# A change to a kernel

A Trainium2 kernel in Tile. Each change is traced through the code before it is run; then its result is given, and at the end why.

## The inputs

The reference program's inputs, by name, type and shape:

~~~text
x: float32 [128, 64, 128]
ctx_1024: float32 [128, 64, 128]
mask_Bx1x1xS2_if1: int32 [128, 1, 1, 64]
g_xattn: float32 [2]
g_ffn: float32 [2]
L0_xattn_Wq: float32 [128, 128]
L0_xattn_bq: float32 [128]
L0_xattn_Wk: float32 [128, 128]
L0_xattn_bk: float32 [128]
L0_xattn_Wv: float32 [128, 128]
L0_xattn_bv: float32 [128]
L0_xattn_Wo: float32 [128, 128]
L0_xattn_bo: float32 [128]
L0_ffn_router_w: float32 [8, 128]
L0_ffn_W1: float32 [8, 128, 512]
L0_ffn_b1: float32 [8, 512]
L0_ffn_W2: float32 [8, 512, 128]
L0_ffn_b2: float32 [8, 128]
L1_xattn_Wv: float32 [8, 8]
L1_xattn_Wk: float32 [8, 8]
L1_xattn_Wq: float32 [8, 8]
L1_xattn_Wo: float32 [128, 128]
L1_xattn_bo: float32 [128]
L1_ffn_gate_w: float32 [128, 4]
L1_ffn_gate_b: float32 [4]
L1_ffn_dp_w1: float32 [128, 64]
L1_ffn_dp_b1: float32 [64]
L1_ffn_dp_w2: float32 [64, 1]
L1_ffn_dp_b2: float32 [1]
L1_ffn_ew1: float32 [4, 128, 256]
L1_ffn_eb1: float32 [4, 256]
L1_ffn_ew2: float32 [4, 256, 128]
L1_ffn_eb2: float32 [4, 128]
~~~

## The kernel

This version passes the check below.

~~~python
from contextlib import ExitStack
import concourse.bass as bass
import concourse.tile as tile
from concourse import mybir
from concourse.masks import make_identity
from concourse._compat import with_exitstack
F32 = mybir.dt.float32
I32 = mybir.dt.int32
AF = mybir.ActivationFunctionType
ALU = mybir.AluOpType
AX = mybir.AxisListType
PSUM = bass.MemoryType.PSUM
P = 128
S = 64
H = 16
HD = 8
G = 512
NT = G // P
E0, F0 = 8, 512
E1, F1 = 4, 256
EPS = 1e-5
NEG = -1e20
@with_exitstack
def tile_gated_cross_attention(ctx: ExitStack, tc: tile.TileContext, a: dict, out: bass.AP):
    nc = tc.nc
    x_d = a["x"].rearrange("b s d -> (b s) d")
    c_d = a["ctx_1024"].rearrange("b s d -> (b s) d")
    m_d = a["mask_Bx1x1xS2_if1"].rearrange("b o q s -> b (o q s)")
    o_d = out.rearrange("b s d -> (b s) d")
    n_groups = x_d.shape[0] // G
    const = ctx.enter_context(tc.tile_pool(name="const", bufs=1))
    io = ctx.enter_context(tc.tile_pool(name="io", bufs=3))
    grp = ctx.enter_context(tc.tile_pool(name="grp", bufs=2))
    att = ctx.enter_context(tc.tile_pool(name="att", bufs=3))
    sml = ctx.enter_context(tc.tile_pool(name="sml", bufs=3))
    ps_s = ctx.enter_context(tc.tile_pool(name="ps_s", bufs=2, space=PSUM))
    ps_t = ctx.enter_context(tc.tile_pool(name="ps_t", bufs=1, space=PSUM))
    ps_av = ctx.enter_context(tc.tile_pool(name="ps_av", bufs=2, space=PSUM))
    ps_mm = ctx.enter_context(tc.tile_pool(name="ps_mm", bufs=2, space=PSUM))
    ps_y = ctx.enter_context(tc.tile_pool(name="ps_y", bufs=1, space=PSUM))
    def mm_tile(name):
        return ps_mm.tile([P, G], F32, tag="mm", name=name)
    def load_group(g):
        rows = bass.ts(g, G)
        xt = io.tile([P, NT, P], F32, tag="x", name=f"x_{g}")
        nc.sync.dma_start(out=xt, in_=x_d[rows, :].rearrange("(t p) d -> p t d", p=P))
        ct = io.tile([P, NT, P], F32, tag="c", name=f"c_{g}")
        nc.sync.dma_start(out=ct, in_=c_d[rows, :].rearrange("(t p) d -> p t d", p=P))
        mi = io.tile([P, NT, S], I32, tag="mi", name=f"mi_{g}")
        for j in range(2):
            src = m_d[2 * NT * g : 2 * NT * (g + 1), :].rearrange("(t j) k -> j t k", j=2)[j]
            nc.sync.dma_start(out=mi[S * j : S * (j + 1)], in_=src.partition_broadcast(S))
        return xt, ct, mi
    ident = const.tile([P, P], F32, name="ident")
    make_identity(nc, ident)
    ahead = {0: load_group(0)}
    def column(name, n=P):
        t = const.tile([P, 1], F32, name=f"col_{name}")
        if n < P:
            nc.gpsimd.memset(t, 0.0)
        nc.sync.dma_start(out=t[:n], in_=a[name].rearrange("(p o) -> p o", o=1))
        return t
    def row(name, n=P):
        t = const.tile([P, n], F32, name=f"row_{name}")
        nc.sync.dma_start(out=t, in_=a[name].partition_broadcast(P))
        return t
    def square(name):
        t = const.tile([P, P], F32, name=f"w_{name}")
        nc.sync.dma_start(out=t, in_=a[name])
        return t
    def transposed(src, n, name):
        pt = mm_tile(f"pt_{name}")
        nc.tensor.transpose(pt[:, :n], src, ident[:n, :n])
        t = const.tile([P, n], F32, name=f"tr_{name}")
        nc.vector.tensor_copy(t, pt[:, :n])
        return t
    wq0, wk0, wv0, wo0 = (square(f"L0_xattn_{w}") for w in ("Wq", "Wk", "Wv", "Wo"))
    bq0, bk0 = column("L0_xattn_bq"), column("L0_xattn_bk")
    bv0, bo0 = row("L0_xattn_bv"), row("L0_xattn_bo")
    bo1 = row("L1_xattn_bo")
    gates = const.tile([P, 4], F32, name="gates")
    nc.sync.dma_start(out=gates[:, 0:2], in_=a["g_xattn"].partition_broadcast(P))
    nc.sync.dma_start(out=gates[:, 2:4], in_=a["g_ffn"].partition_broadcast(P))
    tg = const.tile([P, 4], F32, name="tg")
    nc.scalar.activation(tg, gates, AF.Tanh)
    tg_att = (tg[:, 0:1], tg[:, 1:2])
    tg_ffn = (tg[:, 2:3], tg[:, 3:4])
    w1 = const.tile([P, E0, F0], F32, name="w1")
    w2 = const.tile([P, E0, F0 // P, P], F32, name="w2")
    for e in range(E0):
        nc.gpsimd.dma_start(out=w1[:, e, :], in_=a["L0_ffn_W1"][e])
        nc.gpsimd.dma_start(out=w2[:, e], in_=a["L0_ffn_W2"][e].rearrange("(c f) d -> f c d", f=P))
    ew1 = const.tile([P, E1, F1], F32, name="ew1")
    nc.gpsimd.dma_start(out=ew1, in_=a["L1_ffn_ew1"].rearrange("e d f -> d e f"))
    ew2 = const.tile([P, E1, F1 // P, P], F32, name="ew2")
    nc.gpsimd.dma_start(out=ew2, in_=a["L1_ffn_ew2"].rearrange("e (c f) d -> f e c d", f=P))
    own = const.tile([P, H], F32, name="own")
    nc.vector.tensor_reduce(own, ident.rearrange("p (h d) -> p h d", d=HD), AX.X, ALU.add)
    own4 = const.tile([P, 4], F32, name="own4")
    nc.vector.tensor_reduce(own4, own.rearrange("p (q r) -> p r q", r=4), AX.X, ALU.add)
    bk4 = const.tile([P, 4], F32, name="bk4")
    nc.vector.tensor_scalar(bk4, own4, bk0, None, ALU.mult)
    nc.vector.tensor_scalar(bo0, bo0, tg_att[0], None, ALU.mult)
    nc.vector.tensor_scalar(bo1, bo1, tg_att[1], None, ALU.mult)
    mhalf = const.tile([P, NT], F32, name="mhalf")
    nc.gpsimd.memset(mhalf, -0.5)
    before = const.tile([P, E0, E0], F32, name="before")
    nc.gpsimd.memset(before, 0.0)
    for e in range(1, E0):
        nc.gpsimd.memset(before[:, e, 0:e], 1.0)
    rep = const.tile([HD, H, HD], F32, name="rep")
    nc.vector.tensor_copy(rep, ident[0:HD, 0:HD].unsqueeze(1).to_broadcast([HD, H, HD]))
    def block_diagonal(name):
        wt = const.tile([HD, HD], F32, name=f"wt_{name}")
        nc.sync.dma_start(out=wt, in_=a[name].rearrange("e d -> d e"))
        pr = mm_tile(f"pr_{name}")
        nc.tensor.matmul(pr[:, :HD], rep.rearrange("p h d -> p (h d)"), wt, start=True, stop=True)
        pc = const.tile([P, HD], F32, name=f"pc_{name}")
        nc.vector.tensor_copy(pc, pr[:, :HD])
        t = const.tile([P, H, HD], F32, name=f"bd_{name}")
        nc.vector.tensor_tensor(
            t, pc.unsqueeze(1).to_broadcast([P, H, HD]), own.unsqueeze(2).to_broadcast([P, H, HD]), ALU.mult
        )
        return t.rearrange("p h d -> p (h d)")
    wq1, wk1, wv1 = (block_diagonal(f"L1_xattn_{w}") for w in ("Wq", "Wk", "Wv"))
    wo1 = transposed(square("L1_xattn_Wo"), P, "wo1")
    def even_odd(src, name):
        t = const.tile([P, 2, S], F32, name=f"eo_{name}")
        nc.vector.tensor_copy(
            t.rearrange("p j (a d) -> p a j d", d=HD), src.rearrange("p (a j d) -> p a j d", j=2, d=HD)
        )
        return t
    wv0, wv1, bv0 = even_odd(wv0, "wv0"), even_odd(wv1, "wv1"), even_odd(bv0, "bv0")
    def rows_of(name, n, src):
        t = const.tile([n, src.shape[-1]], F32, name=f"rows_{name}")
        nc.sync.dma_start(out=t, in_=src)
        return t
    rw = transposed(rows_of("rw", E0, a["L0_ffn_router_w"]), E0, "rw")
    b1c = transposed(rows_of("b1", E0 * F0 // P, a["L0_ffn_b1"].rearrange("e (c f) -> (e c) f", f=P)), E0 * F0 // P, "b1")
    b2r = rows_of("b2", E0, a["L0_ffn_b2"])
    eb1c = transposed(rows_of("eb1", E1 * F1 // P, a["L1_ffn_eb1"].rearrange("e (c f) -> (e c) f", f=P)), E1 * F1 // P, "eb1")
    eb2r = rows_of("eb2", E1, a["L1_ffn_eb2"])
    gw = const.tile([P, E1], F32, name="gw")
    nc.sync.dma_start(out=gw, in_=a["L1_ffn_gate_w"])
    gb = row("L1_ffn_gate_b", E1)
    dpb2 = row("L1_ffn_dp_b2", 1)
    dpw1 = const.tile([P, P], F32, name="dpw1")
    nc.gpsimd.memset(dpw1, 0.0)
    nc.sync.dma_start(out=dpw1[:, 0 : P // 2], in_=a["L1_ffn_dp_w1"])
    dpb1 = column("L1_ffn_dp_b1", P // 2)
    dpw2 = const.tile([P, 1], F32, name="dpw2")
    nc.gpsimd.memset(dpw2, 0.0)
    nc.sync.dma_start(out=dpw2[0 : P // 2], in_=a["L1_ffn_dp_w2"])
    VW = 2 * (HD + 1)
    vblks = []
    for i in range(4):
        v = const.tile([P, 4, H // 2, VW], F32, name=f"vblk{i}")
        nc.gpsimd.memset(v, 0.0)
        for j in range(2):
            c = j * (HD + 1) + HD
            nc.gpsimd.memset(v[S * j : S * (j + 1), :, :, c : c + 1], 1.0)
        vblks.append(v)
    count = [0]
    def turned(src, name, pool, tag):
        pt = mm_tile(f"pt_{name}")
        for t in range(NT):
            nc.tensor.transpose(pt[:, bass.ts(t, P)], src[:, t, :], ident)
        r = pool.tile([P, G], F32, tag=tag, name=name)
        nc.scalar.copy(r, pt)
        return r
    def normed(xt, name):
        st = sml.tile([P, NT, 6], F32, tag="st", name=f"st_{name}")
        mv = sml.tile([P, NT, 2], F32, tag="mv", name=f"mv_{name}")
        for t in range(NT):
            nc.vector.bn_stats(st[:, t, :], xt[:, t, :])
        for t in range(NT):
            nc.vector.bn_aggr(mv[:, t, :], st[:, t, :])
        var = sml.tile([P, NT], F32, tag="var", name=f"var_{name}")
        nc.vector.tensor_scalar(var, mv[:, :, 1], EPS, None, ALU.add)
        rstd = sml.tile([P, NT], F32, tag="rstd", name=f"rstd_{name}")
        nc.gpsimd.tensor_tensor(rstd, var, mhalf, ALU.pow)
        xn = grp.tile([P, NT, P], F32, tag="xn", name=f"xn_{name}")
        for t in range(NT):
            nc.vector.tensor_scalar(
                xn[:, t, :], xt[:, t, :], mv[:, t, 0:1], rstd[:, t : t + 1], ALU.subtract, ALU.mult
            )
        return turned(xn, f"xnT_{name}", grp, "xnT")
    def attention(l, g, xt, cT, neg):
        name = f"{l}_{g}"
        wq, wk, wv, wo = ((wq0, wk0, wv0, wo0), (wq1, wk1, wv1, wo1))[l]
        scale = float(1.0 / (HD if l == 0 else P) ** 0.5)
        xT = normed(xt, f"a{name}")
        xb = grp.tile([P, NT, P], F32, tag="xb", name=f"xb_{name}")
        nc.gpsimd.tensor_tensor(
            xb, xt, (bo0, bo1)[l].unsqueeze(1).to_broadcast([P, NT, P]), ALU.add
        )
        pq = mm_tile(f"pq_{name}")
        nc.tensor.matmul(pq, wq, xT, start=True, stop=True)
        qT = grp.tile([P, G], F32, tag="qT", name=f"qT_{name}")
        if l == 0:
            nc.vector.tensor_scalar(qT, pq, bq0, None, ALU.add)
        else:
            nc.vector.tensor_copy(qT, pq)
        pk = mm_tile(f"pk_{name}")
        nc.tensor.matmul(pk, wk, cT, start=True, stop=True)
        kb = grp.tile([P, G // S, 4, S], F32, tag="kb", name=f"kb_{name}")
        pk3 = pk.rearrange("p (b k) -> p b k", k=S)
        for r in range(4):
            if r % 2:
                nc.scalar.activation(
                    kb[:, :, r, :], pk3, AF.Identity,
                    bias=bk4[:, r : r + 1] if l == 0 else 0.0, scale=own4[:, r : r + 1],
                )
            elif l == 0:
                nc.vector.tensor_scalar(kb[:, :, r, :], pk3, bk0, own4[:, r : r + 1], ALU.add, ALU.mult)
            else:
                nc.vector.tensor_scalar(kb[:, :, r, :], pk3, own4[:, r : r + 1], None, ALU.mult)
        x1 = grp.tile([P, NT, P], F32, tag=f"xa{l}", name=f"xa_{name}")
        for u in range(2):
            un = f"{name}_{u}"
            pv = mm_tile(f"pv_{un}")
            vb = vblks[count[0] % len(vblks)]
            count[0] += 1
            for j in range(2):
                half = slice(S * j, S * (j + 1))
                for b in range(4):
                    nc.tensor.matmul(
                        pv[half, bass.ts(b, S)], cT[:, bass.ts(4 * u + b, S)], wv[:, j, :], start=True, stop=True
                    )
                got = pv[half, : 4 * S].rearrange("p (b a d) -> p b a d", b=4, d=HD)
                dst = vb[half, :, :, j * (HD + 1) : j * (HD + 1) + HD]
                if l == 0:
                    nc.vector.tensor_tensor(
                        dst, got,
                        bv0[half, j, :].rearrange("p (a d) -> p a d", d=HD).unsqueeze(1)
                        .to_broadcast([S, 4, H // 2, HD]), ALU.add,
                    )
                else:
                    nc.vector.tensor_copy(dst, got)
            av = [ps_av.tile([P, H // 2, 2 * VW], F32, tag="av", name=f"av_{un}_{p}") for p in range(2)]
            for q in range(4):
                rows = slice(32 * q, 32 * (q + 1))
                sc = ps_s.tile([P, 2, 4, S], F32, tag="sc", name=f"sc_{un}_{q}")
                for p in range(2):
                    for j in range(2):
                        b = 4 * u + 2 * p + j
                        nc.tensor.matmul(
                            sc[S * j : S * (j + 1), p].rearrange("p h k -> p (h k)"),
                            qT[rows, bass.ts(b, S)],
                            kb[rows, b].rearrange("p h k -> p (h k)"),
                            start=True, stop=True,
                        )
                src = sc
                if l == 1:
                    src = att.tile([P, 2, 4, S], F32, tag="scm", name=f"scm_{un}_{q}")
                    nc.vector.tensor_tensor(
                        src, sc, neg[:, 2 * u : 2 * u + 2, :].unsqueeze(2).to_broadcast([P, 2, 4, S]), ALU.add
                    )
                src = src.rearrange("p c h k -> p (c h) k")
                mx = sml.tile([P, 8], F32, tag="mx", name=f"mx_{un}_{q}")
                nc.vector.tensor_reduce(mx, src, AX.X, ALU.max)
                sd = att.tile([P, 8, S], F32, tag="sd", name=f"sd_{un}_{q}")
                nc.vector.tensor_tensor(sd, src, mx.unsqueeze(2).to_broadcast([P, 8, S]), ALU.subtract)
                pt = ps_t.tile([P, 2, 2, P], F32, tag="pt", name=f"ptr_{un}_{q}")
                for c in range(4):
                    nc.tensor.transpose(
                        pt[:, c // 2, c % 2, :], sd[:, 2 * c : 2 * c + 2, :].rearrange("p h k -> p (h k)"), ident
                    )
                ex = att.tile([P, 2, 2, P], F32, tag="ex", name=f"ex_{un}_{q}")
                nc.scalar.activation(ex, pt, AF.Exp, scale=scale)
                for p in range(2):
                    for c in range(2):
                        nc.tensor.matmul(
                            av[p][:, 2 * q + c, :].rearrange("p (j n) -> p j n", j=2),
                            ex[:, p, c, :],
                            vb[:, 2 * p : 2 * p + 2, 2 * q + c, :],
                            start=True, stop=True,
                        )
            ot = att.tile([P, 2, P], F32, tag="ot", name=f"ot_{un}")
            rec = sml.tile([P, 2, H // 2, 2], F32, tag="rec", name=f"rec_{un}")
            for p in range(2):
                for j in range(2):
                    half = slice(S * j, S * (j + 1))
                    mine = av[p][half, :, VW * j : VW * (j + 1)].rearrange("p a (h n) -> p a h n", h=2)
                    nc.vector.reciprocal(rec[half, p], mine[:, :, :, HD])
                    nc.vector.tensor_tensor(
                        ot[half, p].rearrange("p (a h d) -> p a h d", h=2, d=HD),
                        mine[:, :, :, 0:HD],
                        rec[half, p].unsqueeze(3).to_broadcast([S, H // 2, 2, HD]), ALU.mult,
                    )
            po = mm_tile(f"po_{un}")
            for p in range(2):
                nc.tensor.transpose(po[:, bass.ts(p, P)], ot[:, p, :], ident)
            oT = att.tile([P, 2 * P], F32, tag="oT", name=f"oT_{un}")
            nc.scalar.copy(oT, po[:, : 2 * P])
            pw = mm_tile(f"pw_{un}")
            for p in range(2):
                nc.tensor.matmul(pw[:, bass.ts(p, P)], oT[:, bass.ts(p, P)], wo, start=True, stop=True)
            nc.vector.scalar_tensor_tensor(
                x1[:, 2 * u : 2 * u + 2, :].rearrange("p t d -> p (t d)"), pw[:, : 2 * P], tg_att[l],
                xb[:, 2 * u : 2 * u + 2, :].rearrange("p t d -> p (t d)"), ALU.mult, ALU.add,
            )
        return x1
    def ranks(lg, n, name):
        shape = [P, NT, n, n]
        of, other = lg.unsqueeze(3).to_broadcast(shape), lg.unsqueeze(2).to_broadcast(shape)
        gt = sml.tile(shape, F32, tag="gt", name=f"gt_{name}")
        nc.vector.tensor_tensor(gt, other, of, ALU.is_gt)
        eq = sml.tile(shape, F32, tag="eq", name=f"eq_{name}")
        nc.vector.tensor_tensor(eq, other, of, ALU.is_equal)
        for t in range(NT):
            nc.gpsimd.tensor_tensor(eq[:, t], eq[:, t], before[:, 0:n, 0:n], ALU.mult)
        nc.gpsimd.tensor_tensor(gt, gt, eq, ALU.add)
        rk = sml.tile([P, NT, n], F32, tag="rk", name=f"rk_{name}")
        nc.vector.tensor_reduce(rk, gt, AX.X, ALU.add)
        return rk
    def exponentials(lg, n, name):
        top = sml.tile([P, NT], F32, tag="top", name=f"top_{name}")
        nc.vector.tensor_reduce(top, lg, AX.X, ALU.max)
        ex = sml.tile([P, NT, n], F32, tag="gex", name=f"gex_{name}")
        nc.vector.tensor_tensor(ex, lg, top.unsqueeze(2).to_broadcast([P, NT, n]), ALU.subtract)
        nc.scalar.activation(ex, ex, AF.Exp)
        return ex
    def shares(ex, n, name, eps=0.0):
        z = sml.tile([P, NT], F32, tag="z", name=f"z_{name}")
        nc.vector.tensor_reduce(z, ex, AX.X, ALU.add)
        if eps:
            nc.vector.tensor_scalar(z, z, eps, None, ALU.add)
        nc.vector.reciprocal(z, z)
        nc.vector.tensor_tensor(ex, ex, z.unsqueeze(2).to_broadcast([P, NT, n]), ALU.mult)
    def router0(xT, name):
        pl = mm_tile(f"pl_{name}")
        for t in range(NT):
            nc.tensor.matmul(pl[:, bass.ts(t, E0)], xT[:, bass.ts(t, P)], rw, start=True, stop=True)
        lg = sml.tile([P, NT, E0], F32, tag="lg", name=f"lg_{name}")
        nc.vector.tensor_copy(lg.rearrange("p t e -> p (t e)"), pl[:, : NT * E0])
        w = exponentials(lg, E0, name)
        shares(w, E0, f"{name}_all")
        rk = ranks(lg, E0, name)
        nc.vector.scalar_tensor_tensor(w, rk, 2.0, w, ALU.is_lt, ALU.mult)
        shares(w, E0, f"{name}_top", 1e-8)
        return w
    def router1(xT, name):
        ph = mm_tile(f"pd_{name}")
        nc.tensor.matmul(ph, dpw1, xT, start=True, stop=True)
        hd = grp.tile([P, G], F32, tag="hd", name=f"hd_{name}")
        nc.vector.tensor_scalar(hd, ph, dpb1, 0.0, ALU.add, ALU.max)
        pl = mm_tile(f"pl_{name}")
        for t in range(NT):
            nc.tensor.matmul(pl[:, bass.ts(t, E1)], xT[:, bass.ts(t, P)], gw, start=True, stop=True)
        for t in range(NT):
            c = NT * E1 + t
            nc.tensor.matmul(pl[:, c : c + 1], hd[:, bass.ts(t, P)], dpw2, start=True, stop=True)
        lg = sml.tile([P, NT, E1], F32, tag="lg", name=f"lg_{name}")
        nc.vector.tensor_tensor(
            lg, pl[:, : NT * E1].rearrange("p (t e) -> p t e", e=E1),
            gb.unsqueeze(1).to_broadcast([P, NT, E1]), ALU.add,
        )
        z = sml.tile([P, NT], F32, tag="dz", name=f"dz_{name}")
        nc.vector.tensor_scalar(z, pl[:, NT * E1 : NT * E1 + NT], dpb2, None, ALU.add)
        na = sml.tile([P, NT], F32, tag="na", name=f"na_{name}")
        nc.vector.tensor_scalar(na, z, -1.0, None, ALU.mult)
        nc.vector.tensor_tensor(na, na, z, ALU.min)
        w = exponentials(lg, E1, name)
        nc.scalar.activation(na, na, AF.Exp)
        nc.scalar.activation(na, na, AF.Ln, bias=1.0)
        k = sml.tile([P, NT], F32, tag="k", name=f"k_{name}")
        nc.vector.scalar_tensor_tensor(k, z, 0.0, na, ALU.max, ALU.add)
        nc.vector.tensor_scalar(k, k, 0.5, 1.0 / 1.5, ALU.subtract, ALU.mult)
        nc.vector.tensor_scalar(k, k, 0.0, 1.0, ALU.max, ALU.min)
        nc.vector.tensor_scalar(k, k, 3.0, 1.0, ALU.mult, ALU.add)
        ge = sml.tile([P, NT], F32, tag="ge", name=f"ge_{name}")
        nc.vector.tensor_scalar(ge, k, 1.5, None, ALU.is_ge)
        nc.vector.scalar_tensor_tensor(ge, k, 2.5, ge, ALU.is_gt, ALU.add)
        nc.vector.scalar_tensor_tensor(ge, k, 3.5, ge, ALU.is_ge, ALU.add)
        rk = ranks(lg, E1, name)
        nc.vector.tensor_tensor(rk, rk, ge.unsqueeze(2).to_broadcast([P, NT, E1]), ALU.is_le)
        nc.vector.tensor_tensor(w, w, rk, ALU.mult)
        shares(w, E1, name)
        return w
    def experts(l, g, x1, wa, wb, ba, bb, n, f, func, router):
        name = f"f{l}_{g}"
        nf = f // P
        xT = normed(x1, name)
        w = router(xT, name)
        nc.vector.tensor_scalar(w, w, tg_ffn[l], None, ALU.mult)
        pwt = mm_tile(f"pwt_{name}")
        for t in range(NT):
            nc.tensor.transpose(pwt[:n, bass.ts(t, P)], w[:, t, :], ident)
        wT = grp.tile([n, G], F32, tag=f"wT{l}", name=f"wT_{name}")
        nc.vector.tensor_copy(wT, pwt[:n, :])
        pb = mm_tile(f"pb_{name}")
        for t in range(NT):
            nc.tensor.matmul(pb[:, bass.ts(t, P)], wT[:, bass.ts(t, P)], bb, start=True, stop=True)
        xf = x1.rearrange("p t d -> p (t d)")
        nc.vector.tensor_tensor(xf, pb, xf, ALU.add)
        for e in range(n):
            hT = grp.tile([P, nf, G], F32, tag=f"hT{l}", name=f"hT_{name}_{e}")
            for c in range(nf):
                ph = mm_tile(f"ph_{name}_{e}_{c}")
                nc.tensor.matmul(ph, wa[:, e, bass.ts(c, P)], xT, start=True, stop=True)
                i = e * nf + c
                nc.scalar.activation(hT[:, c, :], ph, func, bias=ba[:, i : i + 1])
            y = ps_y.tile([P, NT, P], F32, tag="y", name=f"y_{name}_{e}")
            for t in range(NT):
                for c in range(nf):
                    nc.tensor.matmul(
                        y[:, t, :], hT[:, c, bass.ts(t, P)], wb[:, e, c, :], start=(c == 0), stop=(c == nf - 1)
                    )
            for t in range(NT):
                nc.vector.scalar_tensor_tensor(
                    x1[:, t, :], y[:, t, :], w[:, t, e : e + 1], x1[:, t, :], ALU.mult, ALU.add
                )
        return x1
    for g in range(n_groups):
        xt, ct, mi = ahead.pop(g)
        if g + 1 < n_groups:
            ahead[g + 1] = load_group(g + 1)
        neg = grp.tile([P, NT, S], F32, tag="neg", name=f"neg_{g}")
        nc.vector.tensor_scalar(neg, mi, 0, NEG, ALU.is_equal, ALU.mult)
        cT = turned(ct, f"cT_{g}", grp, "cT")
        xt = attention(0, g, xt, cT, neg)
        xt = experts(0, g, xt, w1, w2, b1c, b2r, E0, F0, AF.Gelu_apprx_tanh, router0)
        xt = attention(1, g, xt, cT, neg)
        xt = experts(1, g, xt, ew1, ew2, eb1c, eb2r, E1, F1, AF.Relu, router1)
        nc.sync.dma_start(out=o_d[bass.ts(g, G), :].rearrange("(t p) d -> p t d", p=P), in_=xt)
_INS = [
    "x", "ctx_1024", "mask_Bx1x1xS2_if1", "g_xattn", "g_ffn",
    "L0_xattn_Wq", "L0_xattn_bq", "L0_xattn_Wk", "L0_xattn_bk", "L0_xattn_Wv", "L0_xattn_bv",
    "L0_xattn_Wo", "L0_xattn_bo",
    "L0_ffn_router_w", "L0_ffn_W1", "L0_ffn_b1", "L0_ffn_W2", "L0_ffn_b2",
    "L1_xattn_Wv", "L1_xattn_Wk", "L1_xattn_Wq", "L1_xattn_Wo", "L1_xattn_bo",
    "L1_ffn_gate_w", "L1_ffn_gate_b", "L1_ffn_dp_w1", "L1_ffn_dp_b1", "L1_ffn_dp_w2", "L1_ffn_dp_b2",
    "L1_ffn_ew1", "L1_ffn_eb1", "L1_ffn_ew2", "L1_ffn_eb2",
]
def kernel(**inputs):
    import numpy as np
    import concourse.bacc as bacc
    from concourse.bass_utils import run_bass_kernel_spmd
    nc = bacc.Bacc("TRN2", target_bir_lowering=False, num_devices=1)
    arrays, args = {}, {}
    for name in _INS:
        arr = np.ascontiguousarray(inputs[name])
        arrays[f"in_{name}"] = arr
        args[name] = nc.dram_tensor(f"in_{name}", arr.shape, mybir.dt.from_np(arr.dtype), kind="ExternalInput").ap()
    out = nc.dram_tensor("out_0", arrays["in_x"].shape, F32, kind="ExternalOutput").ap()
    with tile.TileContext(nc) as tc:
        tile_gated_cross_attention(tc, args, out)
    r = run_bass_kernel_spmd(nc, [arrays], core_ids=[0])
    return r.results[0]["out_0"]
~~~

## The check

Each version is built for the chip and then run in the instruction-level simulator with its race detector on. The run must end, and the outputs must be finite and agree with the reference within bounds. A version can fail by a data race, a semaphore race, a deadlock, NaN or inf, wrong values, a read of memory that it has not written, or a refusal by the build. The simulator fills memory that was never written with NaN and refuses most reads of bytes that still belong to an earlier tile. Tile gives a tile its slot at its first write; tiles of one tag take their slots in the order in which the code first writes them, while other ready work may be reordered; a deadlock over slots is found when the kernel is built. The race detector takes semaphore waits and drains, with what follows from them, as order. Queue order serves between TensorE's matmuls and transposes, except in the row-tile case below; on another engine it does not order a compute instruction's write after an earlier compute instruction's read, whatever the distance. It also counts as data races, when nothing orders them, two engines on one PSUM bank and 32-partition quadrant, reads included; two matmuls from different row tiles of one tiling mode into one bank and quadrant; and two Pool instructions in which different Q7 cores both read or both write the same 16 partitions, the cores being counted from each operand's start partition. A wait on an engine's compute instruction covers its earlier compute instructions. Most reads of SBUF or PSUM bytes last written under another tensor's name are refused, padding included.

## Change 1, to the kernel above

~~~diff
--- before.py
+++ after.py
@@ -29,10 +29,10 @@
     o_d = out.rearrange("b s d -> (b s) d")
     n_groups = x_d.shape[0] // G
     const = ctx.enter_context(tc.tile_pool(name="const", bufs=1))
-    io = ctx.enter_context(tc.tile_pool(name="io", bufs=3))
+    io = ctx.enter_context(tc.tile_pool(name="io", bufs=2))
     grp = ctx.enter_context(tc.tile_pool(name="grp", bufs=2))
     att = ctx.enter_context(tc.tile_pool(name="att", bufs=3))
-    sml = ctx.enter_context(tc.tile_pool(name="sml", bufs=3))
+    sml = ctx.enter_context(tc.tile_pool(name="sml", bufs=2))
     ps_s = ctx.enter_context(tc.tile_pool(name="ps_s", bufs=2, space=PSUM))
     ps_t = ctx.enter_context(tc.tile_pool(name="ps_t", bufs=1, space=PSUM))
     ps_av = ctx.enter_context(tc.tile_pool(name="ps_av", bufs=2, space=PSUM))
@@ -161,11 +161,11 @@
             nc.gpsimd.memset(v[S * j : S * (j + 1), :, :, c : c + 1], 1.0)
         vblks.append(v)
     count = [0]
-    def turned(src, name, pool, tag):
+    def turned(src, name, pool, tag, bufs=None):
         pt = mm_tile(f"pt_{name}")
         for t in range(NT):
             nc.tensor.transpose(pt[:, bass.ts(t, P)], src[:, t, :], ident)
-        r = pool.tile([P, G], F32, tag=tag, name=name)
+        r = pool.tile([P, G], F32, tag=tag, name=name, bufs=bufs)
         nc.scalar.copy(r, pt)
         return r
     def normed(xt, name):
@@ -179,14 +179,15 @@
         nc.vector.tensor_scalar(var, mv[:, :, 1], EPS, None, ALU.add)
         rstd = sml.tile([P, NT], F32, tag="rstd", name=f"rstd_{name}")
         nc.gpsimd.tensor_tensor(rstd, var, mhalf, ALU.pow)
-        xn = grp.tile([P, NT, P], F32, tag="xn", name=f"xn_{name}")
+        xn = grp.tile([P, NT, P], F32, tag=f"xn{name[0]}", name=f"xn_{name}")
         for t in range(NT):
             nc.vector.tensor_scalar(
                 xn[:, t, :], xt[:, t, :], mv[:, t, 0:1], rstd[:, t : t + 1], ALU.subtract, ALU.mult
             )
-        return turned(xn, f"xnT_{name}", grp, "xnT")
-    def attention(l, g, xt, cT, neg):
+        return turned(xn, f"xnT_{name}", grp, f"xnT{name[0]}")
+    def attention(l, g, state):
         name = f"{l}_{g}"
+        xt, cT, neg = state["x"], state["cT"], state["neg"]
         wq, wk, wv, wo = ((wq0, wk0, wv0, wo0), (wq1, wk1, wv1, wo1))[l]
         scale = float(1.0 / (HD if l == 0 else P) ** 0.5)
         xT = normed(xt, f"a{name}")
@@ -215,7 +216,9 @@
                 nc.vector.tensor_scalar(kb[:, :, r, :], pk3, bk0, own4[:, r : r + 1], ALU.add, ALU.mult)
             else:
                 nc.vector.tensor_scalar(kb[:, :, r, :], pk3, own4[:, r : r + 1], None, ALU.mult)
-        x1 = grp.tile([P, NT, P], F32, tag=f"xa{l}", name=f"xa_{name}")
+        x1 = grp.tile([P, NT, P], F32, tag=f"xa{l}", name=f"xa_{name}", bufs=3)
+        state["x"] = x1
+        yield
         for u in range(2):
             un = f"{name}_{u}"
             pv = mm_tile(f"pv_{un}")
@@ -237,6 +240,7 @@
                     )
                 else:
                     nc.vector.tensor_copy(dst, got)
+            yield
             av = [ps_av.tile([P, H // 2, 2 * VW], F32, tag="av", name=f"av_{un}_{p}") for p in range(2)]
             for q in range(4):
                 rows = slice(32 * q, 32 * (q + 1))
@@ -250,6 +254,7 @@
                             kb[rows, b].rearrange("p h k -> p (h k)"),
                             start=True, stop=True,
                         )
+                yield
                 src = sc
                 if l == 1:
                     src = att.tile([P, 2, 4, S], F32, tag="scm", name=f"scm_{un}_{q}")
@@ -261,6 +266,7 @@
                 nc.vector.tensor_reduce(mx, src, AX.X, ALU.max)
                 sd = att.tile([P, 8, S], F32, tag="sd", name=f"sd_{un}_{q}")
                 nc.vector.tensor_tensor(sd, src, mx.unsqueeze(2).to_broadcast([P, 8, S]), ALU.subtract)
+                yield
                 pt = ps_t.tile([P, 2, 2, P], F32, tag="pt", name=f"ptr_{un}_{q}")
                 for c in range(4):
                     nc.tensor.transpose(
@@ -268,6 +274,7 @@
                     )
                 ex = att.tile([P, 2, 2, P], F32, tag="ex", name=f"ex_{un}_{q}")
                 nc.scalar.activation(ex, pt, AF.Exp, scale=scale)
+                yield
                 for p in range(2):
                     for c in range(2):
                         nc.tensor.matmul(
@@ -288,6 +295,7 @@
                         mine[:, :, :, 0:HD],
                         rec[half, p].unsqueeze(3).to_broadcast([S, H // 2, 2, HD]), ALU.mult,
                     )
+            yield
             po = mm_tile(f"po_{un}")
             for p in range(2):
                 nc.tensor.transpose(po[:, bass.ts(p, P)], ot[:, p, :], ident)
@@ -300,7 +308,7 @@
                 x1[:, 2 * u : 2 * u + 2, :].rearrange("p t d -> p (t d)"), pw[:, : 2 * P], tg_att[l],
                 xb[:, 2 * u : 2 * u + 2, :].rearrange("p t d -> p (t d)"), ALU.mult, ALU.add,
             )
-        return x1
+            yield
     def ranks(lg, n, name):
         shape = [P, NT, n, n]
         of, other = lg.unsqueeze(3).to_broadcast(shape), lg.unsqueeze(2).to_broadcast(shape)
@@ -378,11 +386,14 @@
         nc.vector.tensor_tensor(w, w, rk, ALU.mult)
         shares(w, E1, name)
         return w
-    def experts(l, g, x1, wa, wb, ba, bb, n, f, func, router):
+    def experts(l, g, state, wa, wb, ba, bb, n, f, func, router):
+        x1 = state["x"]
         name = f"f{l}_{g}"
         nf = f // P
         xT = normed(x1, name)
+        yield
         w = router(xT, name)
+        yield
         nc.vector.tensor_scalar(w, w, tg_ffn[l], None, ALU.mult)
         pwt = mm_tile(f"pwt_{name}")
         for t in range(NT):
@@ -392,6 +403,7 @@
         pb = mm_tile(f"pb_{name}")
         for t in range(NT):
             nc.tensor.matmul(pb[:, bass.ts(t, P)], wT[:, bass.ts(t, P)], bb, start=True, stop=True)
+        yield
         xf = x1.rearrange("p t d -> p (t d)")
         nc.vector.tensor_tensor(xf, pb, xf, ALU.add)
         for e in range(n):
@@ -401,29 +413,58 @@
                 nc.tensor.matmul(ph, wa[:, e, bass.ts(c, P)], xT, start=True, stop=True)
                 i = e * nf + c
                 nc.scalar.activation(hT[:, c, :], ph, func, bias=ba[:, i : i + 1])
+                yield
             y = ps_y.tile([P, NT, P], F32, tag="y", name=f"y_{name}_{e}")
             for t in range(NT):
                 for c in range(nf):
                     nc.tensor.matmul(
                         y[:, t, :], hT[:, c, bass.ts(t, P)], wb[:, e, c, :], start=(c == 0), stop=(c == nf - 1)
                     )
+                yield
             for t in range(NT):
                 nc.vector.scalar_tensor_tensor(
                     x1[:, t, :], y[:, t, :], w[:, t, e : e + 1], x1[:, t, :], ALU.mult, ALU.add
                 )
-        return x1
-    for g in range(n_groups):
+        if l == 1:
+            nc.sync.dma_start(out=o_d[bass.ts(g, G), :].rearrange("(t p) d -> p t d", p=P), in_=x1)
+    states = {}
+    def first_attention(g):
+        if g >= n_groups:
+            return
         xt, ct, mi = ahead.pop(g)
         if g + 1 < n_groups:
             ahead[g + 1] = load_group(g + 1)
-        neg = grp.tile([P, NT, S], F32, tag="neg", name=f"neg_{g}")
+        neg = grp.tile([P, NT, S], F32, tag="neg", name=f"neg_{g}", bufs=4)
         nc.vector.tensor_scalar(neg, mi, 0, NEG, ALU.is_equal, ALU.mult)
-        cT = turned(ct, f"cT_{g}", grp, "cT")
-        xt = attention(0, g, xt, cT, neg)
-        xt = experts(0, g, xt, w1, w2, b1c, b2r, E0, F0, AF.Gelu_apprx_tanh, router0)
-        xt = attention(1, g, xt, cT, neg)
-        xt = experts(1, g, xt, ew1, ew2, eb1c, eb2r, E1, F1, AF.Relu, router1)
-        nc.sync.dma_start(out=o_d[bass.ts(g, G), :].rearrange("(t p) d -> p t d", p=P), in_=xt)
+        states[g] = {"x": xt, "neg": neg, "cT": turned(ct, f"cT_{g}", grp, "cT", 4)}
+        yield from attention(0, g, states[g])
+    def second_attention(g):
+        if g in states:
+            yield from attention(1, g, states[g])
+    def first_experts(g):
+        if g < n_groups:
+            yield from experts(0, g, states[g], w1, w2, b1c, b2r, E0, F0, AF.Gelu_apprx_tanh, router0)
+    def second_experts(g):
+        if g in states:
+            yield from experts(1, g, states[g], ew1, ew2, eb1c, eb2r, E1, F1, AF.Relu, router1)
+    def both(*parts):
+        for part in parts:
+            yield from part
+    def beside(one, other, n_one, n_other):
+        done = [0, 0]
+        left = [one, other]
+        while any(left):
+            k = 0 if left[0] and (not left[1] or done[0] * n_other <= done[1] * n_one) else 1
+            done[k] += 1
+            if next(left[k], left) is left:
+                left[k] = None
+    beside(first_attention(0), iter(()), 1, 1)
+    for i in range(n_groups + 1):
+        beside(
+            both(second_attention(i - 1), first_attention(i + 1)),
+            both(first_experts(i), second_experts(i - 1)),
+            2 * (1 + 2 * 15), (3 + 8 * 8) + (3 + 4 * 6),
+        )
 _INS = [
     "x", "ctx_1024", "mask_Bx1x1xS2_if1", "g_xattn", "g_ffn",
     "L0_xattn_Wq", "L0_xattn_bq", "L0_xattn_Wk", "L0_xattn_bk", "L0_xattn_Wv", "L0_xattn_bv",
~~~

### Trace

1. Diff inventory, in order.
 - Pools: `io` bufs 3 to 2 (tags x, c, mi); `sml` bufs 3 to 2 (all statistics, router and reciprocal tags).
 - `turned`: new `bufs` argument passed to `pool.tile`.
 - `normed`: tags xn and xnT split into xna/xnf and xnTa/xnTf by `name[0]`.
 - `attention`: becomes a generator; takes x, cT, neg from `state`; xa{l} gets bufs=3; `state["x"] = x1` is stored before the u loop; yields added.
 - `experts`: becomes a generator; takes `x1 = state["x"]` at its start; yields added; the output DMA moves inside for l == 1.
 - Driver: neg and cT bufs=4; four wrappers, `both`, `beside`, and an outer loop of `n_groups + 1` trips.

2. Space, in bytes per partition. Const: 32768 for w1 and w2, 8192 for ew1 and ew2, 9216 for the four vblks, about 12900 for the rest, near 63040. io: 2 × 5120 = 10240. grp: xn 8192, xnT 8192, xb 4096, qT 4096, kb 16384, xa0 and xa1 12288, neg 4096, cT 8192, hd 4096, hT0 16384, hT1 8192, wT0 and wT1 8192, in all 102400. att: 3 × 8192 = 24576. sml: about 6000, of which gt and eq are 4096. The sum is near 206300. The Trainium skill's SBUF page gives about 208 KiB usable, 212992 bytes. It fits with roughly 6.5 KiB left.

3. PSUM: ps_s 2, ps_t 1, ps_av 2, ps_mm 2, ps_y 1, eight banks of 2 KiB, unchanged. Can interleaving starve tag mm? The only mm tile carried over a yield before its last read is `pb` in `experts` (matmuls, yield, then `nc.vector.tensor_tensor(xf, pb, xf, ALU.add)`); `pv` and `ph` are read before their yields. Attention segments consume their mm tiles one after another, so the remaining slot turns over: `po` is released by `nc.scalar.copy(oT, ...)` before `pw` needs it. The add on `pb` needs nothing that attention emits after it. No cycle.

4. Yield counts against the constants. Attention: 1 before the u loop, then per u: 1 after pv, 4 × 3 in the q loop, 1 before `po`, 1 at the end, 15 in all. Thus 31, and two attentions give 62. Experts 0: 3 + 8 × (4 + 4) = 67. Experts 1: 3 + 4 × (2 + 4) = 27. The total of 94 agrees with the constants.

5. Slots with io bufs=2. x_0 is loaded up front, x_1 in `first_attention(0)`, x_2 in `first_attention(1)`. x_2 takes x_0's slot; x_0's last readers are `normed` and the xb add of attention 0_0, both emitted earlier. c_0 and mi_0 are last read by `turned` and by the neg instruction, also earlier. Closed.

6. xa0 with three slots: xa_0_g is allocated in trip g-1, updated by experts in trip g, and read by second attention in trip g+1. In trip g+1, `both` emits second attention g first, then allocates xa_0_{g+2}. Live: g, g+1, g+2. xa_0_{g+3} comes one trip later, after the xb copy of group g. cT and neg need at most three of their four slots. Router weights (tag gex) are one live at a time within the experts stream. The split xn tags keep the long-lived expert xT away from attention's. These hold.

7. First trip, i = 0. `second_attention(-1)` and `second_experts(-1)` find no state and yield nothing. `first_experts(0)` reads xa_0_0, wholly written by the preceding `beside(first_attention(0), iter(()), 1, 1)`. `first_attention(1)`, if it exists, reads x_1. Order is good.

8. Middle trip. Second experts i-1 need xa_1_{i-1} complete, yet second attention i-1 is emitted in the same trip. Does the ratio keep them apart? Second experts start on the 68th call of the other stream. That call is made only when done[0] × 94 > 67 × 62 = 4154, so done[0] is at least 45. Second attention's final write to x1 is emitted by its 31st call. Hence the reader follows all writers. In trip n_groups - 1, `first_attention(n_groups)` is empty, but experts 0 still supply 67 calls and the 31 calls come first.

9. Last trip, i = n_groups. Does the spacing of step 8 remain? `first_experts(n_groups)` fails `if g < n_groups` and yields nothing. `both` therefore enters `second_experts(n_groups - 1)` on the stream's very first call, since that group is in `states`.
 - done = [0, 0]: 0 <= 0, so k = 0. Second attention runs to its first yield: normed, xb, pq, pk, kb, then x1 created and `state["x"] = x1`. Nothing has written x1. done = [1, 0].
 - 1 × 94 <= 0 is false, so k = 1. `experts` takes `x1 = state["x"]`, which is xa_1_{n-1}, and runs `normed(x1, ...)`, whose first instruction is `nc.vector.bn_stats(st[:, t, :], xt[:, t, :])` on all four t.
 - The only writes that should precede it are the `scalar_tensor_tensor` instructions with `pw`, at the ends of u = 0 and u = 1, the 16th and 31st attention calls. They are emitted later.

10. Could something order this read after the writes? Dependencies follow traced order, so the later writes are at most made to wait for the read. The tile gets its slot only at its first write, so at the read it holds none of its own data: the bytes are unwritten or an earlier tile's. The experts' normalised input is undefined.

11. Does the fault depend on the size? With n_groups = 1 the last trip is i = 1 and `second_experts(0)` meets the same state. Every size reaches it. Later, too, `nc.vector.tensor_tensor(xf, pb, xf, ALU.add)` is emitted on the fourth experts call, before the attention's 16th call, again on unwritten bytes; the attention writes would then overwrite its sums.

12. Remaining places: vblks rotate over four by `count[0]`, and only one attention is emitted at a time, so tracking handles reuse. Output DMA for l == 1 is emitted after the last expert update. `next(left[k], left) is left` ends each stream properly.

13. Ranking: the certain fault is the last trip's read of xa_1_{n-1} before any write to it, on every schedule. Wrong values would follow only if that read were let through, and a builder objection to a tile without a slot is a lesser possibility. The forecast is a failure by a read of memory never written.

Verdict before the run: it reads memory that it has not written, or goes out of bounds (chance of passing: 3 in 100).

### Result

The version read memory that it had not written, or went out of bounds.

~~~text
RuntimeError: Attempt to read data for sbuf tensor xa_1_15_17094 (id: 2222) accessed memory that's potentially conflicting with
  - xa_1_12_14144 (line 219, id: 1853)
~~~

## Trying a fix

Step 9 found it. `xa_1_15` is the last group's tile; `xa_1_12`, from line 219, is the earlier owner of its slot under bufs=3. The last trip must emit second attention whole before `second_experts`; other trips already do, so only the driver needs mending.

~~~diff
--- before.py
+++ after.py
@@ -460,5 +460,5 @@
                 left[k] = None
     beside(first_attention(0), iter(()), 1, 1)
-    for i in range(n_groups + 1):
+    for i in range(n_groups):
         beside(
             both(second_attention(i - 1), first_attention(i + 1)),
@@ -466,4 +466,5 @@
             2 * (1 + 2 * 15), (3 + 8 * 8) + (3 + 4 * 6),
         )
+    beside(both(second_attention(n_groups - 1), second_experts(n_groups - 1)), iter(()), 1, 1)
 _INS = [
     "x", "ctx_1024", "mask_Bx1x1xS2_if1", "g_xattn", "g_ffn",
~~~

The final `both` exhausts second attention before `second_experts` starts, so both writes of `xa_1_15` precede `bn_stats` and `state["x"]` is already the new tile. Trips 0 to 15 keep the spacing of step 8, and no tile or slot is added. `iter(())` ends after one call and the other stream runs on. The remaining risk is a race in the interleaved part that the first error hid. Chance of passing: 91 in 100.

The patched version passed the check.

The pass confirms that emitting second attention whole before `second_experts` removes the fault; the patched version was not run on a chip. It cures the ordering and adds no more than the data need, giving up only an alternation in the last trip that this dependence never allowed. `state["x"] = x1` is still published before the tile is filled; moving it after the u loop would be no cure alone, since in the last trip the experts would then take `xa_0_15`, the tile that the second attention reads, and so miss that attention's result.

## Why change 1 failed

The deciding rule is the check's: most reads of bytes that still belong to an earlier tile are refused, the read of `xa_1_15` among them, and Tile gives a tile its slot only at its first write. Before the change, `attention` returned x1 after its u loop, and the next line called `experts`.

A chip would be harmed, by the code's emitted order (not run): the experts would normalise stale data, and the later attention writes would replace the sums put into x1.

The trace in hindsight. The forecast named the right kind of failure. Step 9 decided it. Step 8 recounts correctly: 4154 / 94 is above 44, so at least 45 calls against the 31 needed, and the patched version keeps that ratio for the ordinary trips. Step 10 left open "unwritten or an earlier tile's"; the message settles it as the latter. The misplaced `pb` add of step 11 has the same cause and is also put in order by the patched version. The message came from a run, so the build had got past allocation, as step 2 expected.

To carry over. When generators are interleaved by a call ratio and share a tile through a state entry, trace the first and last trips with the empty generators removed, and check that every writer is still emitted before the reader.
